# A change to a kernel

A Trainium2 kernel in raw Bass. Each change is traced through the code before it is run; then its result is given, and at the end why.

## The inputs

From the reference program:

~~~python
kernel_name = 'mk_adj_ffn_d1_adj_r2_e4d03a'
~~~

The reference program's inputs, by name, type and shape:

~~~text
x: float32 [16, 512, 256]
adj: float32 [16, 512, 512]
L0_gnn_W1: float32 [512, 256]
L0_gnn_b1: float32 [512]
L0_gnn_gamma: float32 [512]
L0_gnn_beta: float32 [512]
L0_gnn_W2: float32 [256, 512]
L0_gnn_b2: float32 [256]
L0_ffn_weight: float32 [256, 256]
~~~

## The kernel

This version passes the check below. Parts that the changes do not touch are left out, as marked.

~~~python
import concourse.bass as bass
from concourse import mybir
from concourse.alu_op_type import AluOpType as ALU
from contextlib import ExitStack
def adjacency_gnn_then_fp8_ffn(nc, x, adj, W1, b1, gamma, beta, W2, b2, ffn_w, out):
    FP32, FP16, BF16, U32 = mybir.dt.float32, mybir.dt.float16, mybir.dt.bfloat16, mybir.dt.uint32
    ACT = mybir.ActivationFunctionType
    AX = mybir.AxisListType
    ALL_REDUCE_MAX = bass.bass_isa.ReduceOp.max
    PART = 128
    G, C, D = x.shape
    F = W1.shape[0]
    TILES = C // PART
    DT = D // PART
    FT = F // PART
    assert (TILES, DT, FT) == (4, 2, 4) and G % 2 == 0 and G >= 6 and W2.shape == (D, F) and ffn_w.shape == (D, D)
    PAIRS = TILES // 2
    EPS = 1e-5
    FP8_MAX = 448.0
    AMAX_FLOOR = 1e-12
    SMALLEST = 1.2e-38
    M_SCALE = 64.0
    Z_DOWN = 1.0 / 16.0
    Z_SCALE = M_SCALE * Z_DOWN
    W_SCALE = 256.0
    X_DOWN = 1.0 / 16.0
    X_SCALE = W_SCALE * X_DOWN
    EXPONENT = 0x7F800000
    WEIGHT_FLOOR = 1e-30
    ROUND_FLOOR = 1.5 * 2.0 ** -6
    ROUND_SCALE = float(2 ** 20 - 1)
    W_PAD = 4
    U_STRIDE = D + 2
    x_dram = x.rearrange("g (p k) d -> g p k d", k=TILES)
    adj_dram = adj.rearrange("g (p k) e -> g p k e", k=TILES)
    out_dram = out.rearrange("g (p k) d -> g p k d", k=TILES)
    edge_w_dram = adj[:, 0, :]
    with ExitStack() as ctx:
        def sb(name, shape, dt):
            return ctx.enter_context(nc.sbuf_tensor(name, shape, dt))
        rows = sb("rows", [PART, 240], FP32)
        taken = [0]
        def small(*shape):
            size = 1
            for s in shape:
                size *= s
            at, taken[0] = taken[0], taken[0] + size
            part = rows[:, at:at + size]
            return part if len(shape) == 1 else part.rearrange("p (a b) -> p a b", b=shape[1])
        def sem(name):
            return ctx.enter_context(nc.semaphore(name))
        x1 = sb("x1", [PART, G, TILES, D], FP32)
# ... lines 53 to 55 left out
        w2_hi = sb("w2_hi", [PART, FT, D], FP16)
        w2_lo = sb("w2_lo", [PART, FT, D], FP16)
# ... lines 58 to 61 left out
        beta_col = sb("beta_col", [PART, FT], FP32)
        ident = sb("ident", [PART, PART], FP32)
# ... lines 64 to 69 left out
        adj_in = sb("adj_in", [PART, TILES, C], FP32)
        H = [sb(f"H{p}", [PART, TILES, C], FP16) for p in range(2)]
        HT = [sb(f"HT{p}", [PART, TILES, C], FP16) for p in range(2)]
        u = sb("u", [PART, TILES, D], FP32)
        u_hi = sb("u_hi", [PART, TILES, U_STRIDE], FP16)
        u_lo = sb("u_lo", [PART, TILES, D], FP16)
        m_hi = sb("m_hi", [PART, TILES, D], FP16)
        m_lo = sb("m_lo", [PART, TILES, D], FP16)
# ... lines 78 to 94 left out
        count64 = small(TILES)
        binv64 = small(TILES)
# ... lines 97 to 117 left out
        w_amax = small(4)
# ... lines 119 to 122 left out
        w_mul = small(4)
        dinv_mul = small(2)
        bias_mul = small(1)
        bias_col = small(DT)
# ... lines 127 to 131 left out
        w2T_raw = setup[:, 3072:4096].rearrange("p (k d) -> p k d", k=FT)
        w2g_raw = setup[:, 4096:5120].rearrange("p (k d) -> p k d", k=FT)
        edge_rows = setup[:, 5120:5632]
# ... lines 135 to 140 left out
        ffn_raw = setup[:, 7168:7680]
# ... lines 142 to 145 left out
        q_nat = [HT[p][:, 0:2, :].rearrange("p a b -> p (a b)").bitcast(BF16) for p in range(2)]
        qT = [HT[p][:, 2:4, :].bitcast(BF16) for p in range(2)]
        bank = [ctx.enter_context(nc.psum_tensor(f"bank{i}", [PART, 512], FP32)) for i in range(8)]
        p_banks = [bank[0], bank[1], bank[2], bank[0]]
        p2_banks = [bank[1], bank[2], bank[0], bank[1]]
        o_banks = [bank[2], bank[0], bank[1], bank[2]]
        t_banks = [bank[3], bank[4], bank[5], bank[3]]
# ... lines 153 to 159 left out
        x_in, adj_fetched = sem("x_in"), sem("adj_fetched")
        w1_in, w2_in, ffn_in, edge_in, vec_in = sem("w1_in"), sem("w2_in"), sem("ffn_in"), sem("edge_in"), sem("vec_in")
        ident_zero, ident_done, consts_done, ident16_done = sem("ident_zero"), sem("ident_done"), sem("consts_done"), sem("ident16_done")
        edge_rows_zero, edge_rows_T, setup_vec = sem("edge_rows_zero"), sem("edge_rows_T"), sem("setup_vec")
        w1_T, w2_T, bias_T = sem("w1_T"), sem("w2_T"), sem("bias_T")
        w1T_copied, w2T_copied = sem("w1T_copied"), sem("w2T_copied")
        amax_rows, amax_all, scales_done = sem("amax_rows"), sem("amax_all"), sem("scales_done")
        w2g_done, bias_col_psum, bias_col_done, bias_out = sem("w2g_done"), sem("bias_col_psum"), sem("bias_col_done"), sem("bias_out")
        w1_hi_done, w2_hi_done, weights_done, edge_w_done, bias_done = (
            sem("w1_hi_done"), sem("w2_hi_done"), sem("weights_done"), sem("edge_w_done"), sem("bias_done"))
# ... lines 170 to 174 left out
        H_done, HT_psum, HT_done, edge_w_copied = sem("H_done"), sem("HT_psum"), sem("HT_done"), sem("edge_w_copied")
        p_psum, binv_done, m_hi_done, m_lo_done = sem("p_psum"), sem("binv_done"), sem("m_hi_done"), sem("m_lo_done")
        z_psum, z_hi_done, z_lo_done = sem("z_psum"), sem("z_hi_done"), sem("z_lo_done")
        d_psum, dve_chain = sem("d_psum"), sem("dve_chain")
# ... lines 179 to 191 left out
        def wait(eng, semaphore, count):
            if isinstance(count, int) and count <= 0:
                return
            eng.wait_ge(semaphore, count)
        def run_steps(eng, step):
            for n in range(3):
                step(n, n % 2, n)
            with eng.Fori(3, G - 2, 2) as n:
                step(n, 1, None)
                step(n + 1, 0, None)
            for n in range(G - 1, G + 2):
                step(n, n % 2, n)
        def run_ffn_steps(eng, step):
            for n in range(2):
                step(n, n % 2, n)
            with eng.Fori(2, G - 3, 2) as n:
                step(n, 0, None)
                step(n + 1, 1, None)
            for n in range(G - 2, G + 2):
                step(n, n % 2, n)
        def first_order(at):
            if at == 1:
                return ((True, (0, 1, 2, 3)), (False, (0, 1, 2, 3)))
            return ((True, (0, 1, 2)), (False, (0, 1, 2)), (True, (3,)), (False, (3,)))
        def live(at, g_ahead):
            return at is None or 0 <= at + g_ahead < G
        @block.sync
        def _(sp):
            sp.dma_start(x1[:, 0, :, :], x_dram[0]).then_inc(x_in, 16)
            sp.dma_start(adj_in[:, :, :], adj_dram[0]).then_inc(adj_fetched, 16)
            sp.dma_start(w1_raw, W1.rearrange("(k p) d -> p k d", p=PART)).then_inc(w1_in, 16)
            sp.dma_start(w2_raw, W2.rearrange("(k p) f -> p k f", p=PART)).then_inc(w2_in, 16)
            sp.dma_start(ffn_raw.rearrange("p (k d) -> p k d", k=DT), ffn_w.rearrange("(k p) d -> p k d", p=PART)).then_inc(ffn_in, 16)
            def fetch(g):
                wait(sp, x_in, 16 * g)
                sp.dma_start(x1[:, bass.ds(g, 1), :, :], x_dram[bass.ds(g, 1)].rearrange("g p k d -> p g k d")).then_inc(x_in, 16)
                wait(sp, H_done, g)
                sp.dma_start(adj_in[:, :, :], adj_dram[bass.ds(g, 1)].rearrange("g p k e -> p (g k) e")).then_inc(adj_fetched, 16)
            with sp.Fori(1, G) as g:
                fetch(g)
            with sp.Fori(0, G) as g:
                sp.wait_ge(y_done, (g + 1) * PAIRS)
                sp.dma_start(out_dram[bass.ds(g, 1)].rearrange("g p k d -> p g k d"), x1[:, bass.ds(g, 1), :, :]).then_inc(out_stored, 16)
            sp.wait_ge(out_stored, 16 * G)
        @block.gpsimd
        def _(pool):
# ... lines 238 to 247 left out
            def x_inverse_std(g):
                pool.wait_ge(x_moments, g + 1)
                nc.gpsimd.tensor_tensor(x_var[:, :], x_mv[:, :, 1], eps_col[:, :], ALU.add).then_inc(x_var_done, 1)
                pool.wait_ge(x_var_done, g + 1)
                nc.gpsimd.tensor_tensor(x_rstd[:, :], x_var[:, :], minus_half[:, :], ALU.pow).then_inc(x_rstd_done, 1)
            def u_low(g):
                pool.wait_ge(u_hi_done, g + 1)
                wait(pool, p_psum, TILES * g)
                nc.gpsimd.tensor_tensor(u_lo[:, :, :], u[:, :, :], u_hi[:, :, 0:D], ALU.subtract).then_inc(u_lo_done, 1)
            def make_base(g):
                nc.gpsimd.tensor_tensor(u[:, :, :], u[:, :, :], b2_all[:, :].unsqueeze(1).to_broadcast([PART, TILES, D]), ALU.add).then_inc(base_half, 1)
                pool.wait_ge(base_half, g + 1)
                nc.gpsimd.tensor_tensor(pool_gate[:, :], eps_col[:, :], eps_col[:, :], ALU.add)
                base = x1[:, bass.ds(g, 1), :, :].rearrange("p g k d -> p (g k) d")
                nc.gpsimd.tensor_tensor(base, base, u[:, :, :], ALU.add).then_inc(base_done, 1)
            def fetch_edge_w(g):
                wait(pool, d_psum, g)
                nc.gpsimd.tensor_copy(edge_w_now[:, :, :], edge_w[:, :, bass.ds(g, 1), :].rearrange("p k g c -> p (k g) c")).then_inc(edge_w_copied, 1)
            def normalise_h(g):
                pool.wait_ge(sq_done, TILES * (g + 1))
                nc.gpsimd.tensor_tensor(h_var[:, :], h_sq[:, :], one_by_f[:, :], ALU.mult).then_inc(h_var_done, 1)
                pool.wait_ge(h_var_done, 2 * g + 1)
                nc.gpsimd.tensor_tensor(h_var[:, :], h_var[:, :], eps_col[:, :], ALU.add).then_inc(h_var_done, 1)
                pool.wait_ge(h_var_done, 2 * g + 2)
                nc.gpsimd.tensor_tensor(h_rstd[:, :], h_var[:, :], minus_half[:, :], ALU.pow).then_inc(h_rstd_done, 1)
                pool.wait_ge(h_rstd_done, g + 1)
                nc.gpsimd.tensor_tensor(h_shift[:, :], h_neg_mean[:, :], h_rstd[:, :], ALU.mult).then_inc(h_shift_done, 1)
                pool.wait_ge(h_shift_done, g + 1)
                nc.gpsimd.tensor_tensor(pool_gate[:, :], eps_col[:, :], eps_col[:, :], ALU.add)
                for t in (2, 3):
                    nc.gpsimd.tensor_scalar(h[:, t, :], h[:, t, :], h_rstd[:, t:t + 1], h_shift[:, t:t + 1], ALU.mult, ALU.add).then_inc(h_done_pool, 1)
            def v_inverse_std(g):
                pool.wait_ge(v_moments, g + 1)
                nc.gpsimd.tensor_tensor(v_var[:, :], v_mv[:, :, 1], eps_col[:, :], ALU.add).then_inc(v_var_done, 1)
                nc.gpsimd.tensor_scalar(v_neg_mean[:, :], v_mv[:, :, 0], -1.0, 0.0, ALU.mult, ALU.add).then_inc(v_var_done, 1)
                pool.wait_ge(v_var_done, 2 * (g + 1))
                nc.gpsimd.tensor_tensor(v_rstd[:, :], v_var[:, :], minus_half[:, :], ALU.pow).then_inc(v_rstd_done, 1)
                pool.wait_ge(v_rstd_done, g + 1)
                nc.gpsimd.tensor_tensor(v_shift[:, :], v_neg_mean[:, :], v_rstd[:, :], ALU.mult).then_inc(v_shift_done, 1)
# ... lines 287 to 295 left out
            def step(n, par, at):
# ... lines 297 to 303 left out
                if at == 0:
                    pool.wait_ge(w2T_copied, PAIRS)
                    nc.gpsimd.tensor_tensor(w2g_raw, w2T_raw, gamma_col[:, :].unsqueeze(2).to_broadcast([PART, FT, D]),
                                            ALU.mult).then_inc(w2g_done, 1)
                if live(at, 0):
                    normalise_h(n)
                if at == 0:
                    pool.wait_ge(amax_rows, 4)
                    nc.gpsimd.partition_all_reduce(w_amax_all[:, 1:4], w_amax[:, 1:4], PART, ALL_REDUCE_MAX).then_inc(amax_all, 1)
                    make_base(1)
                if live(at, -1):
                    v_inverse_std(n - 1)
            run_steps(pool, step)
            pool.wait_ge(row_amax_done, 1)
            nc.gpsimd.partition_all_reduce(ffn_scale[:, 1:2], ffn_scale[:, 0:1], PART, ALL_REDUCE_MAX).then_inc(all_amax_done, 1)
            def ffn_step(n, par, at):
                if live(at, 0):
                    pool.wait_ge(q_sum_done, n + 1)
                    wait(pool, qT_psum, n - 1)
                    nc.gpsimd.tensor_tensor(q_nat[par], q_sum[par], q_rounder[par], ALU.subtract).then_inc(q_done, 1)
            run_ffn_steps(pool, ffn_step)
        @block.scalar
        def _(act):
# ... lines 327 to 333 left out
            def u_high(g):
                act.wait_ge(u_done, TILES * (g + 1))
                wait(act, p_psum, TILES * g)
                nc.scalar.activation(u_hi[:, :, 0:D], u[:, :, :], ACT.Copy).then_inc(u_hi_done, 1)
# ... lines 338 to 341 left out
            def step(n, par, at):
                for is_m, tiles in first_order(at):
                    for j in tiles:
                        if is_m and live(at, 0):
                            act.wait_ge(binv_done, TILES * n + j + 1)
                            nc.scalar.activation(m_hi[:, j, :], p_banks[j][:, 0:D], ACT.Copy, scale=binv64[:, j:j + 1]).then_inc(m_hi_done, 1)
                        if not is_m and live(at, -1):
                            act.wait_ge(hT_psum, TILES * (n - 1) + j + 1)
                            nc.scalar.activation(hT_hi[:, j, :], t_banks[j][:, :], ACT.Copy).then_inc(hT_hi_done, 1)
                if at == 0:
                    act.wait_ge(scales_done, 1)
                    for k in range(DT):
                        nc.scalar.activation(w1_hi[:, k, :], w1T_raw[:, k, :], ACT.Copy, scale=w_mul[:, 0:1]).then_inc(w1_hi_done, 1)
                if at == 1:
                    act.wait_ge(scales_done, 2)
                    nc.scalar.activation(w2_hi[:, :, :], w2g_raw, ACT.Copy, scale=w_mul[:, 1:2]).then_inc(w2_hi_done, 1)
                if live(at, 0):
                    for k in range(DT):
                        act.wait_ge(z_psum, DT * n + k + 1)
                        nc.scalar.activation(z_hi[:, k, :], z_banks[k][:, :], ACT.Copy, scale=Z_DOWN).then_inc(z_hi_done, 1)
                if at == 0:
                    for q in range(PAIRS):
# ... lines 364 to 382 left out
                for is_m, t in ((True, 0), (True, 1), (False, 0), (True, 2), (False, 1), (True, 3), (False, 2), (False, 3)):
                    if (is_m, t) == (False, 0) and live(at, 0):
                        act.wait_ge(mean_done, n + 1)
                    if is_m and live(at, -1):
                        act.wait_ge(p2_psum, TILES * (n - 1) + t + 1)
                        nc.scalar.activation(m_hi[:, t, :], p2_banks[t][:, 0:D], ACT.Copy, scale=binv[1 - par][:, t:t + 1]).then_inc(m2_hi_done, 1)
                    if not is_m and live(at, 0):
                        nc.scalar.activation(squares[t], h[:, t, :], ACT.Square, bias=h_neg_mean[:, t:t + 1],
                                             accum_out=h_sq[:, t:t + 1]).then_inc(sq_done, 1)
                if live(at, 0):
                    act.wait_ge(h_shift_done, n + 1)
                    for t in range(2):
                        nc.scalar.activation(h[:, t, :], h[:, t, :], ACT.Identity,
                                             bias=h_shift[:, t:t + 1], scale=h_rstd[:, t:t + 1]).then_inc(h_done, 1)
            run_steps(act, step)
            act.wait_ge(ffn_scales_done, 1)
            def magnitude(g, par, first):
                if not first:
                    act.wait_ge(q_rounder_done, g - 1)
                nc.scalar.activation(q_abs[par], v[:, bass.ds(g, 1), :, :].rearrange("p g k d -> p (g k d)"), ACT.Abs,
                                     scale=ffn_scale[:, 4:5]).then_inc(q_abs_done, 1)
            magnitude(0, 0, True)
            magnitude(1, 1, True)
            def ffn_step(n, par, at):
                if live(at, 2):
                    magnitude(n + 2, par, False)
                if live(at, 0):
                    act.wait_ge(qT_psum, n + 1)
                    wait(act, y_psum, PAIRS * (n - 1))
                    nc.scalar.activation(qT[par], qT_banks[par][:, :].bitcast(BF16).rearrange("p (k c) -> p k c", k=DT),
                                         ACT.Copy).then_inc(qT_done, 1)
            run_ffn_steps(act, ffn_step)
        @block.vector
        def _(dve):
            chain = [0]
            def link(ins, k=1):
                chain[0] += k
                ins.then_inc(setup_vec, 1)
                dve.wait_ge(setup_vec, chain[0])
# ... lines 422 to 427 left out
            def x_statistics(g):
                dve.wait_ge(x_in, 16 * (g + 1))
                nc.vector.memset(dve_gate[:, 0:1], 0.0)
                for t in range(TILES):
                    nc.vector.bn_stats(x_six[:, t, :], x1[:, bass.ds(g, 1), t, :].rearrange("p g d -> p (g d)")).then_inc(x_six_done, 1)
                dve.wait_ge(x_six_done, TILES * (g + 1))
                nc.vector.memset(dve_gate[:, 1:2], 0.0)
                for t in range(TILES):
                    ins = nc.vector.bn_aggr(x_mv[:, t, :], x_six[:, t, :])
                ins.then_inc(x_moments, 1)
            def make_u(g):
                dve.wait_ge(x_rstd_done, g + 1)
                wait(dve, base_done, g)
                for t in range(TILES):
                    nc.vector.tensor_scalar(u[:, t, :], x1[:, bass.ds(g, 1), t, :].rearrange("p g d -> p (g d)"),
                                            x_mv[:, t, 0:1], x_rstd[:, t:t + 1], ALU.subtract, ALU.mult).then_inc(u_done, 1)
            def make_mask(g, par):
                dve.wait_ge(adj_fetched, 16 * (g + 1))
                nc.vector.tensor_scalar(H[par][:, :, :], adj_in[:, :, :], 0.0, None, ALU.not_equal).then_inc(H_done, 1)
            x_statistics(0)
            make_u(0)
            make_mask(0, 0)
            dve.wait_ge(edge_rows_T, 1)
            edge_psum = bank[7][:, :].rearrange("p (k c) -> p k c", k=TILES)[:, :, 0:G]
            link(nc.vector.tensor_copy(edge_cols, edge_psum))
            nc.vector.tensor_copy(edge_w[:, :, :, 0], edge_cols).then_inc(edge_w_done, 1)
            dve.wait_ge(edge_w_done, 1)
            link(nc.vector.tensor_tensor(edge_rest, edge_cols, edge_w[:, :, :, 0], ALU.subtract))
            nc.vector.tensor_copy(edge_w[:, :, :, 1], edge_rest).then_inc(edge_w_done, 1)
            dve.wait_ge(edge_w_done, 2)
            link(nc.vector.tensor_tensor(edge_rest2, edge_rest, edge_w[:, :, :, 1], ALU.subtract))
            nc.vector.tensor_copy(edge_w[:, :, :, 2], edge_rest2).then_inc(edge_w_done, 1)
            dve.wait_ge(w1_in, 16)
            nc.vector.tensor_reduce(w_amax[:, 0:1], w1_raw, AX.XY, ALU.max, apply_absolute_value=True).then_inc(amax_rows, 1)
            x_statistics(1)
            def scale_w1():
                dve.wait_ge(amax_all, 1)
                link(nc.vector.tensor_scalar(w_safe[:, 0:1], w_amax_all[:, 0:1], WEIGHT_FLOOR, None, ALU.max))
                link(nc.vector.tensor_scalar(w_pow2[:, 0:1].bitcast(U32), w_safe[:, 0:1].bitcast(U32), EXPONENT, None, ALU.bitwise_and))
                link(nc.vector.reciprocal(w_inv[:, 0:1], w_pow2[:, 0:1]))
                nc.vector.tensor_scalar(w_mul[:, 0:1], w_inv[:, 0:1], W_SCALE, None, ALU.mult).then_inc(scales_done, 1)
                link(nc.vector.tensor_scalar(dinv_mul[:, 0:1], w_pow2[:, 0:1], 1.0 / (Z_SCALE * W_SCALE), None, ALU.mult))
            def magnitudes():
                dve.wait_ge(w2g_done, 1)
                nc.vector.tensor_reduce(w_amax[:, 1:2], w2g_raw, AX.XY, ALU.max, apply_absolute_value=True).then_inc(amax_rows, 1)
                dve.wait_ge(ffn_in, 16)
                nc.vector.tensor_reduce(w_amax[:, 3:4], ffn_raw, AX.X, ALU.max, apply_absolute_value=True).then_inc(amax_rows, 1)
                link(nc.vector.tensor_reduce(w_amax[:, 2:3], bias_col[:, :], AX.X, ALU.max, apply_absolute_value=True))
                nc.vector.tensor_scalar(w_amax[:, 2:3], w_amax[:, 2:3], 1.0 / F, None, ALU.mult).then_inc(amax_rows, 1)
            def scale_w2():
                dve.wait_ge(amax_all, 2)
                link(nc.vector.tensor_tensor(w_safe[:, 1:2], w_amax_all[:, 1:2], w_amax_all[:, 2:3], ALU.max))
                link(nc.vector.tensor_scalar(w_safe[:, 1:2], w_safe[:, 1:2], WEIGHT_FLOOR, None, ALU.max))
                link(nc.vector.tensor_scalar(w_pow2[:, 1:2].bitcast(U32), w_safe[:, 1:2].bitcast(U32), EXPONENT, None, ALU.bitwise_and))
                link(nc.vector.reciprocal(w_inv[:, 1:2], w_pow2[:, 1:2]))
                nc.vector.tensor_scalar(w_mul[:, 1:2], w_inv[:, 1:2], W_SCALE, None, ALU.mult).then_inc(scales_done, 1)
                nc.vector.tensor_scalar(bias_mul[:, :], w_inv[:, 1:2], X_SCALE, None, ALU.mult)
                link(nc.vector.tensor_scalar(dinv_mul[:, 1:2], w_pow2[:, 1:2], 1.0 / X_SCALE, None, ALU.mult))
                nc.vector.tensor_scalar(dinv2[0][:, :], dinv[:, :], dinv_mul[:, 1:2], None, ALU.mult).then_inc(dinv2_done, 1)
                link(nc.vector.tensor_scalar(bias_f, bias_f, bias_mul[:, :], None, ALU.mult))
                link(nc.vector.tensor_copy(bias_hi_f, bias_f))
                link(nc.vector.tensor_tensor(bias_lo_f, bias_f, bias_hi_f, ALU.subtract))
                for q in range(PAIRS):
                    nc.vector.tensor_copy(bias_row[0:1, q, :], bias_hi_f[0:1, :]).then_inc(bias_done, 1)
                    nc.vector.tensor_copy(bias_row[32:33, q, :], bias_lo_f[32:33, :]).then_inc(bias_done, 1)
            def round_ffn_weight():
                link(nc.vector.tensor_scalar(w_safe[:, 3:4], w_amax_all[:, 3:4], AMAX_FLOOR, None, ALU.max))
                link(nc.vector.reciprocal(w_inv[:, 3:4], w_safe[:, 3:4]))
                link(nc.vector.tensor_scalar(w_mul[:, 3:4], w_inv[:, 3:4], FP8_MAX, None, ALU.mult))
                link(nc.vector.reciprocal(ffn_scale[:, 6:7], w_mul[:, 3:4]))
                link(nc.vector.tensor_scalar(wq_in, ffn_raw, w_mul[:, 3:4], None, ALU.mult))
                link(nc.vector.scalar_tensor_tensor(wq_rounder, wq_in, -1.0, wq_in, ALU.mult, ALU.max))
                link(nc.vector.tensor_scalar(wq_rounder, wq_rounder, ROUND_FLOOR, ROUND_SCALE, ALU.max, ALU.mult))
                link(nc.vector.tensor_tensor(wq_sum, wq_in, wq_rounder, ALU.add))
                link(nc.vector.tensor_tensor(wq[:, :, :].rearrange("p k d -> p (k d)"), wq_sum, wq_rounder, ALU.subtract))
            def step(n, par, at):
                def maskT_out(j):
                    dve.wait_ge(HT_psum, 2 * n + j + 1)
                    nc.vector.tensor_copy(HT[par][:, 2 * j:2 * j + 2, :].rearrange("p a c -> p (a c)"),
                                          ht_banks[j][:, :].bitcast(FP16)).then_inc(HT_done, 1)
                def m_low(j):
                    dve.wait_ge(m_hi_done, TILES * n + j + 1)
                    nc.vector.scalar_tensor_tensor(m_lo[:, j, :], p_banks[j][:, 0:D], binv64[:, j:j + 1], m_hi[:, j, :],
                                                   ALU.mult, ALU.subtract).then_inc(m_lo_done, 1)
                def h_low(t):
                    dve.wait_ge(hT_hi_done, TILES * (n - 1) + t + 1)
                    nc.vector.tensor_tensor(hT_lo[:, t, :], t_banks[t][:, :], hT_hi[:, t, :], ALU.subtract).then_inc(hT_lo_done, 1)
                def invert_count(j):
                    dve.wait_ge(p_psum, TILES * n + j + 1)
                    nc.vector.tensor_scalar(count64[:, j:j + 1], p_banks[j][:, D:D + 1], 1.0, 1.0 / M_SCALE, ALU.max, ALU.mult).then_inc(dve_chain, 1)
                    dve.wait_ge(dve_chain, 5 * n + j + 1)
                    nc.vector.reciprocal(binv64[:, j:j + 1], count64[:, j:j + 1]).then_inc(binv_done, 1)
                m_before_h = ((maskT_out, 0), (invert_count, 0), (invert_count, 1), (m_low, 0), (invert_count, 2), (m_low, 1), (m_low, 2))
                h_before_m = ((h_low, 0), (h_low, 1))
                m_last = ((invert_count, 3), (maskT_out, 1), (m_low, 3))
                h_last = ((h_low, 2), (h_low, 3))
                order = m_before_h + m_last + h_before_m + h_last if at == 1 else m_before_h + h_before_m + m_last + h_last
                for work, j in order:
                    if at == 1 and (work, j) == (h_low, 0):
                        scale_w2()
                    if live(at, -1 if work is h_low else 0):
                        work(j)
                if at == 0:
                    scale_w1()
                if at == 1:
                    dve.wait_ge(w2_hi_done, 1)
                    nc.vector.scalar_tensor_tensor(w2_lo[:, :, :], w2g_raw, w_mul[:, 1:2], w2_hi[:, :, :],
                                                   ALU.mult, ALU.subtract).then_inc(weights_done, 1)
                if at == G:
                    round_ffn_weight()
                if live(at, 0):
# ... lines 539 to 544 left out
                    for t in range(TILES):
                        ins = nc.vector.bn_aggr(v_mv[:, t, :], v_six[:, t, :])
                    ins.then_inc(v_moments, 1)
                if live(at, 1) and at != 0:
                    x_statistics(n + 1)
                if at == 0:
                    for k in range(DT):
                        dve.wait_ge(w1_hi_done, k + 1)
                        nc.vector.scalar_tensor_tensor(w1_lo[:, k, :], w1T_raw[:, k, :], w_mul[:, 0:1], w1_hi[:, k, :],
                                                       ALU.mult, ALU.subtract).then_inc(weights_done, 1)
                if live(at, 0):
                    for k in range(DT):
                        dve.wait_ge(z_hi_done, DT * n + k + 1)
                        nc.vector.scalar_tensor_tensor(z_lo[:, k, :], z_banks[k][:, :], Z_DOWN, z_hi[:, k, :],
                                                       ALU.mult, ALU.subtract).then_inc(z_lo_done, 1)
                if live(at, 1):
                    make_u(n + 1)
                if live(at, 0):
                    dve.wait_ge(d_psum, n + 1)
                    nc.vector.tensor_reduce(deg[:, :], d_bank[:, 0:TILES * W_PAD].rearrange("p (k c) -> p k c", c=W_PAD), AX.X, ALU.add).then_inc(deg_steps, 1)
                    dve.wait_ge(deg_steps, 4 * n + 1)
                    nc.vector.tensor_scalar(deg_pos[:, :], deg[:, :], 0.0, None, ALU.is_gt)
# ... lines 567 to 584 left out
                if live(at, 0):
                    dve.wait_ge(dinv1_done, n + 1)
                    if at == 0:
                        dve.wait_ge(vec_in, 64)
                    for t in range(TILES):
                        if at == 0 and t == 2:
                            dve.wait_ge(bias_col_psum, 1)
                            nc.vector.tensor_copy(bias_col[:, :], bank[0][:, 0:DT]).then_inc(bias_col_done, 1)
                        dve.wait_ge(a_psum, TILES * n + t + 1)
                        nc.vector.scalar_tensor_tensor(h[:, t, :], a_banks[t][:, :], dinv1[:, t:t + 1], b1_all[:, :],
                                                       ALU.mult, ALU.add).then_inc(a_done, 1)
                    dve.wait_ge(relu_done, TILES * (n + 1))
                    nc.vector.tensor_scalar(h_neg_mean[:, :], h_sum[:, :], -1.0 / F, None, ALU.mult).then_inc(mean_done, 1)
                if live(at, -1):
                    for t in range(TILES):
                        dve.wait_ge(m2_hi_done, TILES * (n - 1) + t + 1)
                        nc.vector.scalar_tensor_tensor(m_lo[:, t, :], p2_banks[t][:, 0:D], binv[1 - par][:, t:t + 1], m_hi[:, t, :],
                                                       ALU.mult, ALU.subtract).then_inc(m2_lo_done, 1)
                if live(at, 1):
                    make_mask(n + 1, 1 - par)
                if at == 0:
                    dve.wait_ge(bias_T, 1)
                    nc.vector.tensor_copy(bias_f, bank[0][:, D:2 * D]).then_inc(bias_out, 1)
                    magnitudes()
                if live(at, -1):
                    dve.wait_ge(base_done, n)
                    dve.wait_ge(dinv2_done, n)
# ... lines 612 to 632 left out
            def rounder(g, par):
                dve.wait_ge(q_abs_done, g + 1)
                nc.vector.tensor_scalar(q_rounder[par], q_abs[par], ROUND_FLOOR, ROUND_SCALE, ALU.max, ALU.mult).then_inc(q_rounder_done, 1)
# ... lines 636 to 652 left out
        def _(pe):
            pe.wait_ge(ident_done, 1)
            pe.wait_ge(edge_in, 16)
            for k in range(TILES):
                ins = nc.tensor.transpose(bank[7][:, PART * k:PART * (k + 1)], edge_rows[:, PART * k:PART * (k + 1)], ident[:, :])
            ins.then_inc(edge_rows_T, 1)
            pe.wait_ge(w1_in, 16)
            for k in range(DT):
# ... lines 661 to 665 left out
            def step(n, par, at):
                mask, maskT, old_mask, old_maskT = H[par], HT[par], H[1 - par], HT[1 - par]
                if live(at, 0):
                    pe.wait_ge(H_done, n + 1)
                    wait(pe, deg_steps, 4 * n - 3)
                    if at == 0:
                        pe.wait_ge(edge_w_done, 3)
                    for j in range(2):
                        for e in range(2):
                            for t in range(TILES):
# ... lines 676 to 680 left out
                    if at == 1:
                        pe.wait_ge(bias_out, 1)
                def edge_sums(j):
                    if j < 3:
                        wait(pe, x1_done, TILES * (n - 2) + j + 2)
                    else:
                        pe.wait_ge(m_lo_done, TILES * n + 1)
                    for k in range(TILES):
                        nc.tensor.matmul(p_banks[j][:, 0:D + 1], mask[:, k, PART * j:PART * (j + 1)], u_hi[:, k, 0:D + 1],
                                         start=(k == 0), stop=False)
                        ins = nc.tensor.matmul(p_banks[j][:, 0:D], mask[:, k, PART * j:PART * (j + 1)], u_lo[:, k, :],
                                               start=False, stop=(k == TILES - 1))
                    ins.then_inc(p_psum, 1)
                def transpose_h(t):
                    pe.wait_ge((h_done, h_done_pool)[t // 2], 2 * (n - 1) + t % 2 + 1)
                    if t == 3:
                        pe.wait_ge(hT_lo_done, TILES * (n - 1) + 1)
                    for k in range(FT):
                        ins = nc.tensor.transpose(t_banks[t][:, PART * k:PART * (k + 1)], h[:, t, PART * k:PART * (k + 1)], ident[:, :])
                    ins.then_inc(hT_psum, 1)
# ... lines 701 to 755 left out
                if live(at, 0):
                    if at == 0:
                        pe.wait_ge(weights_done, DT)
                    pe.wait_ge(z_lo_done, DT * (n + 1))
                    for t in range(TILES):
                        if at == 0 and t == 2:
                            pe.wait_ge(vec_in, 64)
                            pe.wait_ge(w2T_copied, PAIRS)
                            pe.wait_ge(m_lo_done, TILES)
                            for o in range(DT):
                                for f in range(FT):
                                    ins = nc.tensor.matmul(bank[0][:, o:o + 1], w2T_raw[:, f, PART * o:PART * (o + 1)], beta_col[:, f:f + 1],
                                                           start=(f == 0), stop=(f == FT - 1))
                            ins.then_inc(bias_col_psum, 1)
                        if at == 0 and t == 3:
                            pe.wait_ge(bias_col_done, 1)
                            for o in range(DT):
                                ins = nc.tensor.matmul(bank[0][:, D + PART * o:D + PART * (o + 1)], bias_col[:, o:o + 1].to_broadcast([PART, PART]),
                                                       ident[:, :], start=True, stop=True)
                            ins.then_inc(bias_T, 1)
                        if t in (1, 2):
                            wait(pe, xw_lo_done, PAIRS * (n - 1) + t)
                        if t == 3:
                            pe.wait_ge(a_done, TILES * n + 1)
# ... lines 780 to 782 left out
                            nc.tensor.matmul(a_banks[t][:, :], hi, w1_lo[:, k, :], start=False, stop=False)
                            ins = nc.tensor.matmul(a_banks[t][:, :], lo, w1_hi[:, k, :], start=False, stop=(k == DT - 1))
                        ins.then_inc(a_psum, 1)
                if live(at, -1):
                    pe.wait_ge(xw_lo_done, PAIRS * n)
                    for j in range(TILES):
                        if j < 3:
# ... lines 790 to 819 left out
            def transpose_q(g, par):
                pe.wait_ge(q_done, g + 1)
                for k in range(DT):
                    for t in range(TILES):
                        ins = nc.tensor.transpose(qT_banks[par][:, :].bitcast(BF16)[:, C * k + PART * t:C * k + PART * (t + 1)],
                                                  q_nat[par][:, D * t + PART * k:D * t + PART * (k + 1)], ident_bf[:, :])
                ins.then_inc(qT_psum, 1)
            def ffn_step(n, par, at):
                if live(at, 0):
                    transpose_q(n, par)
                    pe.wait_ge(qT_done, n + 1)
                    for q in range(PAIRS):
                        wait(pe, y_done, PAIRS * (n - 2) + q + 1)
                        for tt in range(2):
                            t = 2 * q + tt
                            for k in range(DT):
                                ins = nc.tensor.matmul(y_banks[par][q][:, D * tt:D * (tt + 1)], qT[par][:, k, PART * t:PART * (t + 1)], wq[:, k, :],
                                                       start=(k == 0), stop=(k == DT - 1))
                        ins.then_inc(y_psum, 1)
            pe.wait_ge(x1_done, TILES * G)
            run_ffn_steps(pe, ffn_step)
_INS = ["x", "adj", "L0_gnn_W1", "L0_gnn_b1", "L0_gnn_gamma", "L0_gnn_beta", "L0_gnn_W2", "L0_gnn_b2", "L0_ffn_weight"]
def kernel(**inputs):
# ... lines 843 to 848 left out
    for name in _INS:
        a = _np.ascontiguousarray(inputs[name])
        arrays[f"in_{name}_dram"] = a
        args.append(nc.dram_tensor(f"in_{name}_dram", a.shape, _mybir.dt.from_np(a.dtype), kind="ExternalInput").ap())
    shape = arrays["in_x_dram"].shape
    args.append(nc.dram_tensor("out_0_dram", shape, _mybir.dt.float32, kind="ExternalOutput").ap())
# ... lines 855 to 858 left out
~~~

## The check

Each version is built for the chip and then run in the instruction-level simulator with its race detector on. The run must end, and the outputs must be finite and agree with the reference within bounds. A version can fail by a data race, a semaphore race, a deadlock, NaN or inf, wrong values, a read of memory that it has not written, or a refusal by the build. The simulator fills memory that was never written with NaN and refuses most reads of bytes that still belong to an earlier tile. The race detector takes semaphore waits and drains, with what follows from them, as order. Queue order serves between TensorE's matmuls and transposes, except in the row-tile case below; on another engine it does not order a compute instruction's write after an earlier compute instruction's read, whatever the distance. It also counts as data races, when nothing orders them, two engines on one PSUM bank and 32-partition quadrant, reads included; two matmuls from different row tiles of one tiling mode into one bank and quadrant; and two Pool instructions in which different Q7 cores both read or both write the same 16 partitions, the cores being counted from each operand's start partition. A wait on an engine's compute instruction covers its earlier compute instructions. Most reads of SBUF or PSUM bytes last written under another tensor's name are refused, padding included.

## Change 1, to the kernel above

~~~diff
--- before.py
+++ after.py
@@ -146,7 +146,8 @@
         q_nat = [HT[p][:, 0:2, :].rearrange("p a b -> p (a b)").bitcast(BF16) for p in range(2)]
         qT = [HT[p][:, 2:4, :].bitcast(BF16) for p in range(2)]
         bank = [ctx.enter_context(nc.psum_tensor(f"bank{i}", [PART, 512], FP32)) for i in range(8)]
-        p_banks = [bank[0], bank[1], bank[2], bank[0]]
+        def p_bank(j, at):
+            return bank[7] if (j, at) == (3, 1) else bank[j % 3]
         p2_banks = [bank[1], bank[2], bank[0], bank[1]]
         o_banks = [bank[2], bank[0], bank[1], bank[2]]
         t_banks = [bank[3], bank[4], bank[5], bank[3]]
@@ -217,18 +218,22 @@
             return at is None or 0 <= at + g_ahead < G
         @block.sync
         def _(sp):
-            sp.dma_start(x1[:, 0, :, :], x_dram[0]).then_inc(x_in, 16)
-            sp.dma_start(adj_in[:, :, :], adj_dram[0]).then_inc(adj_fetched, 16)
+            def fetch_x(g):
+                wait(sp, x_in, 16 * g)
+                sp.dma_start(x1[:, bass.ds(g, 1), :, :], x_dram[bass.ds(g, 1)].rearrange("g p k d -> p g k d")).then_inc(x_in, 16)
+            def fetch_adj(g):
+                wait(sp, H_done, g)
+                sp.dma_start(adj_in[:, :, :], adj_dram[bass.ds(g, 1)].rearrange("g p k e -> p (g k) e")).then_inc(adj_fetched, 16)
+            fetch_x(0)
+            fetch_adj(0)
             sp.dma_start(w1_raw, W1.rearrange("(k p) d -> p k d", p=PART)).then_inc(w1_in, 16)
+            fetch_x(1)
             sp.dma_start(w2_raw, W2.rearrange("(k p) f -> p k f", p=PART)).then_inc(w2_in, 16)
             sp.dma_start(ffn_raw.rearrange("p (k d) -> p k d", k=DT), ffn_w.rearrange("(k p) d -> p k d", p=PART)).then_inc(ffn_in, 16)
-            def fetch(g):
-                wait(sp, x_in, 16 * g)
-                sp.dma_start(x1[:, bass.ds(g, 1), :, :], x_dram[bass.ds(g, 1)].rearrange("g p k d -> p g k d")).then_inc(x_in, 16)
-                wait(sp, H_done, g)
-                sp.dma_start(adj_in[:, :, :], adj_dram[bass.ds(g, 1)].rearrange("g p k e -> p (g k) e")).then_inc(adj_fetched, 16)
-            with sp.Fori(1, G) as g:
-                fetch(g)
+            with sp.Fori(1, G - 1) as g:
+                fetch_adj(g)
+                fetch_x(g + 1)
+            fetch_adj(G - 1)
             with sp.Fori(0, G) as g:
                 sp.wait_ge(y_done, (g + 1) * PAIRS)
                 sp.dma_start(out_dram[bass.ds(g, 1)].rearrange("g p k d -> p g k d"), x1[:, bass.ds(g, 1), :, :]).then_inc(out_stored, 16)
@@ -305,11 +310,11 @@
                     pool.wait_ge(w2T_copied, PAIRS)
                     nc.gpsimd.tensor_tensor(w2g_raw, w2T_raw, gamma_col[:, :].unsqueeze(2).to_broadcast([PART, FT, D]),
                                             ALU.mult).then_inc(w2g_done, 1)
-                if live(at, 0):
-                    normalise_h(n)
-                if at == 0:
                     pool.wait_ge(amax_rows, 4)
                     nc.gpsimd.partition_all_reduce(w_amax_all[:, 1:4], w_amax[:, 1:4], PART, ALL_REDUCE_MAX).then_inc(amax_all, 1)
+                if live(at, 0):
+                    normalise_h(n)
+                if at == 0:
                     make_base(1)
                 if live(at, -1):
                     v_inverse_std(n - 1)
@@ -344,7 +349,7 @@
                     for j in tiles:
                         if is_m and live(at, 0):
                             act.wait_ge(binv_done, TILES * n + j + 1)
-                            nc.scalar.activation(m_hi[:, j, :], p_banks[j][:, 0:D], ACT.Copy, scale=binv64[:, j:j + 1]).then_inc(m_hi_done, 1)
+                            nc.scalar.activation(m_hi[:, j, :], p_bank(j, at)[:, 0:D], ACT.Copy, scale=binv64[:, j:j + 1]).then_inc(m_hi_done, 1)
                         if not is_m and live(at, -1):
                             act.wait_ge(hT_psum, TILES * (n - 1) + j + 1)
                             nc.scalar.activation(hT_hi[:, j, :], t_banks[j][:, :], ACT.Copy).then_inc(hT_hi_done, 1)
@@ -352,9 +357,6 @@
                     act.wait_ge(scales_done, 1)
                     for k in range(DT):
                         nc.scalar.activation(w1_hi[:, k, :], w1T_raw[:, k, :], ACT.Copy, scale=w_mul[:, 0:1]).then_inc(w1_hi_done, 1)
-                if at == 1:
-                    act.wait_ge(scales_done, 2)
-                    nc.scalar.activation(w2_hi[:, :, :], w2g_raw, ACT.Copy, scale=w_mul[:, 1:2]).then_inc(w2_hi_done, 1)
                 if live(at, 0):
                     for k in range(DT):
                         act.wait_ge(z_psum, DT * n + k + 1)
@@ -389,6 +391,9 @@
                     if not is_m and live(at, 0):
                         nc.scalar.activation(squares[t], h[:, t, :], ACT.Square, bias=h_neg_mean[:, t:t + 1],
                                              accum_out=h_sq[:, t:t + 1]).then_inc(sq_done, 1)
+                if at == 0:
+                    act.wait_ge(scales_done, 2)
+                    nc.scalar.activation(w2_hi[:, :, :], w2g_raw, ACT.Copy, scale=w_mul[:, 1:2]).then_inc(w2_hi_done, 1)
                 if live(at, 0):
                     act.wait_ge(h_shift_done, n + 1)
                     for t in range(2):
@@ -448,7 +453,7 @@
             make_u(0)
             make_mask(0, 0)
             dve.wait_ge(edge_rows_T, 1)
-            edge_psum = bank[7][:, :].rearrange("p (k c) -> p k c", k=TILES)[:, :, 0:G]
+            edge_psum = bank[2][:, :].rearrange("p (k c) -> p k c", k=TILES)[:, :, 0:G]
             link(nc.vector.tensor_copy(edge_cols, edge_psum))
             nc.vector.tensor_copy(edge_w[:, :, :, 0], edge_cols).then_inc(edge_w_done, 1)
             dve.wait_ge(edge_w_done, 1)
@@ -459,7 +464,6 @@
             nc.vector.tensor_copy(edge_w[:, :, :, 2], edge_rest2).then_inc(edge_w_done, 1)
             dve.wait_ge(w1_in, 16)
             nc.vector.tensor_reduce(w_amax[:, 0:1], w1_raw, AX.XY, ALU.max, apply_absolute_value=True).then_inc(amax_rows, 1)
-            x_statistics(1)
             def scale_w1():
                 dve.wait_ge(amax_all, 1)
                 link(nc.vector.tensor_scalar(w_safe[:, 0:1], w_amax_all[:, 0:1], WEIGHT_FLOOR, None, ALU.max))
@@ -470,8 +474,7 @@
             def magnitudes():
                 dve.wait_ge(w2g_done, 1)
                 nc.vector.tensor_reduce(w_amax[:, 1:2], w2g_raw, AX.XY, ALU.max, apply_absolute_value=True).then_inc(amax_rows, 1)
-                dve.wait_ge(ffn_in, 16)
-                nc.vector.tensor_reduce(w_amax[:, 3:4], ffn_raw, AX.X, ALU.max, apply_absolute_value=True).then_inc(amax_rows, 1)
+                dve.wait_ge(bias_col_done, 1)
                 link(nc.vector.tensor_reduce(w_amax[:, 2:3], bias_col[:, :], AX.X, ALU.max, apply_absolute_value=True))
                 nc.vector.tensor_scalar(w_amax[:, 2:3], w_amax[:, 2:3], 1.0 / F, None, ALU.mult).then_inc(amax_rows, 1)
             def scale_w2():
@@ -507,14 +510,14 @@
                                           ht_banks[j][:, :].bitcast(FP16)).then_inc(HT_done, 1)
                 def m_low(j):
                     dve.wait_ge(m_hi_done, TILES * n + j + 1)
-                    nc.vector.scalar_tensor_tensor(m_lo[:, j, :], p_banks[j][:, 0:D], binv64[:, j:j + 1], m_hi[:, j, :],
+                    nc.vector.scalar_tensor_tensor(m_lo[:, j, :], p_bank(j, at)[:, 0:D], binv64[:, j:j + 1], m_hi[:, j, :],
                                                    ALU.mult, ALU.subtract).then_inc(m_lo_done, 1)
                 def h_low(t):
                     dve.wait_ge(hT_hi_done, TILES * (n - 1) + t + 1)
                     nc.vector.tensor_tensor(hT_lo[:, t, :], t_banks[t][:, :], hT_hi[:, t, :], ALU.subtract).then_inc(hT_lo_done, 1)
                 def invert_count(j):
                     dve.wait_ge(p_psum, TILES * n + j + 1)
-                    nc.vector.tensor_scalar(count64[:, j:j + 1], p_banks[j][:, D:D + 1], 1.0, 1.0 / M_SCALE, ALU.max, ALU.mult).then_inc(dve_chain, 1)
+                    nc.vector.tensor_scalar(count64[:, j:j + 1], p_bank(j, at)[:, D:D + 1], 1.0, 1.0 / M_SCALE, ALU.max, ALU.mult).then_inc(dve_chain, 1)
                     dve.wait_ge(dve_chain, 5 * n + j + 1)
                     nc.vector.reciprocal(binv64[:, j:j + 1], count64[:, j:j + 1]).then_inc(binv_done, 1)
                 m_before_h = ((maskT_out, 0), (invert_count, 0), (invert_count, 1), (m_low, 0), (invert_count, 2), (m_low, 1), (m_low, 2))
@@ -523,16 +526,10 @@
                 h_last = ((h_low, 2), (h_low, 3))
                 order = m_before_h + m_last + h_before_m + h_last if at == 1 else m_before_h + h_before_m + m_last + h_last
                 for work, j in order:
-                    if at == 1 and (work, j) == (h_low, 0):
-                        scale_w2()
                     if live(at, -1 if work is h_low else 0):
                         work(j)
                 if at == 0:
                     scale_w1()
-                if at == 1:
-                    dve.wait_ge(w2_hi_done, 1)
-                    nc.vector.scalar_tensor_tensor(w2_lo[:, :, :], w2g_raw, w_mul[:, 1:2], w2_hi[:, :, :],
-                                                   ALU.mult, ALU.subtract).then_inc(weights_done, 1)
                 if at == G:
                     round_ffn_weight()
                 if live(at, 0):
@@ -545,9 +542,11 @@
                     for t in range(TILES):
                         ins = nc.vector.bn_aggr(v_mv[:, t, :], v_six[:, t, :])
                     ins.then_inc(v_moments, 1)
-                if live(at, 1) and at != 0:
+                if live(at, 1):
                     x_statistics(n + 1)
                 if at == 0:
+                    dve.wait_ge(ffn_in, 16)
+                    nc.vector.tensor_reduce(w_amax[:, 3:4], ffn_raw, AX.X, ALU.max, apply_absolute_value=True).then_inc(amax_rows, 1)
                     for k in range(DT):
                         dve.wait_ge(w1_hi_done, k + 1)
                         nc.vector.scalar_tensor_tensor(w1_lo[:, k, :], w1T_raw[:, k, :], w_mul[:, 0:1], w1_hi[:, k, :],
@@ -559,6 +558,8 @@
                                                        ALU.mult, ALU.subtract).then_inc(z_lo_done, 1)
                 if live(at, 1):
                     make_u(n + 1)
+                if at == 0:
+                    make_mask(1, 1)
                 if live(at, 0):
                     dve.wait_ge(d_psum, n + 1)
                     nc.vector.tensor_reduce(deg[:, :], d_bank[:, 0:TILES * W_PAD].rearrange("p (k c) -> p k c", c=W_PAD), AX.X, ALU.add).then_inc(deg_steps, 1)
@@ -587,25 +588,30 @@
                     if at == 0:
                         dve.wait_ge(vec_in, 64)
                     for t in range(TILES):
-                        if at == 0 and t == 2:
-                            dve.wait_ge(bias_col_psum, 1)
-                            nc.vector.tensor_copy(bias_col[:, :], bank[0][:, 0:DT]).then_inc(bias_col_done, 1)
                         dve.wait_ge(a_psum, TILES * n + t + 1)
                         nc.vector.scalar_tensor_tensor(h[:, t, :], a_banks[t][:, :], dinv1[:, t:t + 1], b1_all[:, :],
                                                        ALU.mult, ALU.add).then_inc(a_done, 1)
                     dve.wait_ge(relu_done, TILES * (n + 1))
                     nc.vector.tensor_scalar(h_neg_mean[:, :], h_sum[:, :], -1.0 / F, None, ALU.mult).then_inc(mean_done, 1)
+                if at == 0:
+                    dve.wait_ge(bias_col_psum, 1)
+                    nc.vector.tensor_copy(bias_col[:, :], bank[0][:, 0:DT]).then_inc(bias_col_done, 1)
                 if live(at, -1):
                     for t in range(TILES):
                         dve.wait_ge(m2_hi_done, TILES * (n - 1) + t + 1)
                         nc.vector.scalar_tensor_tensor(m_lo[:, t, :], p2_banks[t][:, 0:D], binv[1 - par][:, t:t + 1], m_hi[:, t, :],
                                                        ALU.mult, ALU.subtract).then_inc(m2_lo_done, 1)
-                if live(at, 1):
+                if live(at, 1) and at != 0:
                     make_mask(n + 1, 1 - par)
                 if at == 0:
+                    magnitudes()
                     dve.wait_ge(bias_T, 1)
                     nc.vector.tensor_copy(bias_f, bank[0][:, D:2 * D]).then_inc(bias_out, 1)
-                    magnitudes()
+                    dve.wait_ge(bias_out, 1)
+                    scale_w2()
+                    dve.wait_ge(w2_hi_done, 1)
+                    nc.vector.scalar_tensor_tensor(w2_lo[:, :, :], w2g_raw, w_mul[:, 1:2], w2_hi[:, :, :],
+                                                   ALU.mult, ALU.subtract).then_inc(weights_done, 1)
                 if live(at, -1):
                     dve.wait_ge(base_done, n)
                     dve.wait_ge(dinv2_done, n)
@@ -654,7 +660,7 @@
             pe.wait_ge(ident_done, 1)
             pe.wait_ge(edge_in, 16)
             for k in range(TILES):
-                ins = nc.tensor.transpose(bank[7][:, PART * k:PART * (k + 1)], edge_rows[:, PART * k:PART * (k + 1)], ident[:, :])
+                ins = nc.tensor.transpose(bank[2][:, PART * k:PART * (k + 1)], edge_rows[:, PART * k:PART * (k + 1)], ident[:, :])
             ins.then_inc(edge_rows_T, 1)
             pe.wait_ge(w1_in, 16)
             for k in range(DT):
@@ -668,8 +674,6 @@
                 if live(at, 0):
                     pe.wait_ge(H_done, n + 1)
                     wait(pe, deg_steps, 4 * n - 3)
-                    if at == 0:
-                        pe.wait_ge(edge_w_done, 3)
                     for j in range(2):
                         for e in range(2):
                             for t in range(TILES):
@@ -681,14 +685,18 @@
                     if at == 1:
                         pe.wait_ge(bias_out, 1)
                 def edge_sums(j):
+                    if at == 0 and j == 2:
+                        pe.wait_ge(edge_w_done, 3)
                     if j < 3:
                         wait(pe, x1_done, TILES * (n - 2) + j + 2)
+                    elif at == 1:
+                        pe.wait_ge(HT_done, 2 * (n + 1))
                     else:
                         pe.wait_ge(m_lo_done, TILES * n + 1)
                     for k in range(TILES):
-                        nc.tensor.matmul(p_banks[j][:, 0:D + 1], mask[:, k, PART * j:PART * (j + 1)], u_hi[:, k, 0:D + 1],
+                        nc.tensor.matmul(p_bank(j, at)[:, 0:D + 1], mask[:, k, PART * j:PART * (j + 1)], u_hi[:, k, 0:D + 1],
                                          start=(k == 0), stop=False)
-                        ins = nc.tensor.matmul(p_banks[j][:, 0:D], mask[:, k, PART * j:PART * (j + 1)], u_lo[:, k, :],
+                        ins = nc.tensor.matmul(p_bank(j, at)[:, 0:D], mask[:, k, PART * j:PART * (j + 1)], u_lo[:, k, :],
                                                start=False, stop=(k == TILES - 1))
                     ins.then_inc(p_psum, 1)
                 def transpose_h(t):
@@ -758,21 +766,6 @@
                         pe.wait_ge(weights_done, DT)
                     pe.wait_ge(z_lo_done, DT * (n + 1))
                     for t in range(TILES):
-                        if at == 0 and t == 2:
-                            pe.wait_ge(vec_in, 64)
-                            pe.wait_ge(w2T_copied, PAIRS)
-                            pe.wait_ge(m_lo_done, TILES)
-                            for o in range(DT):
-                                for f in range(FT):
-                                    ins = nc.tensor.matmul(bank[0][:, o:o + 1], w2T_raw[:, f, PART * o:PART * (o + 1)], beta_col[:, f:f + 1],
-                                                           start=(f == 0), stop=(f == FT - 1))
-                            ins.then_inc(bias_col_psum, 1)
-                        if at == 0 and t == 3:
-                            pe.wait_ge(bias_col_done, 1)
-                            for o in range(DT):
-                                ins = nc.tensor.matmul(bank[0][:, D + PART * o:D + PART * (o + 1)], bias_col[:, o:o + 1].to_broadcast([PART, PART]),
-                                                       ident[:, :], start=True, stop=True)
-                            ins.then_inc(bias_T, 1)
                         if t in (1, 2):
                             wait(pe, xw_lo_done, PAIRS * (n - 1) + t)
                         if t == 3:
@@ -783,6 +776,19 @@
                             nc.tensor.matmul(a_banks[t][:, :], hi, w1_lo[:, k, :], start=False, stop=False)
                             ins = nc.tensor.matmul(a_banks[t][:, :], lo, w1_hi[:, k, :], start=False, stop=(k == DT - 1))
                         ins.then_inc(a_psum, 1)
+                if at == 0:
+                    pe.wait_ge(vec_in, 64)
+                    pe.wait_ge(w2T_copied, PAIRS)
+                    for o in range(DT):
+                        for f in range(FT):
+                            ins = nc.tensor.matmul(bank[0][:, o:o + 1], w2T_raw[:, f, PART * o:PART * (o + 1)], beta_col[:, f:f + 1],
+                                                   start=(f == 0), stop=(f == FT - 1))
+                    ins.then_inc(bias_col_psum, 1)
+                    pe.wait_ge(bias_col_done, 1)
+                    for o in range(DT):
+                        ins = nc.tensor.matmul(bank[0][:, D + PART * o:D + PART * (o + 1)], bias_col[:, o:o + 1].to_broadcast([PART, PART]),
+                                               ident[:, :], start=True, stop=True)
+                    ins.then_inc(bias_T, 1)
                 if live(at, -1):
                     pe.wait_ge(xw_lo_done, PAIRS * n)
                     for j in range(TILES):
~~~

### Trace

1. The diff, hunk by hunk.
   - `p_banks` becomes `p_bank(j, at)`: bank[7] for (3, 1), otherwise bank[j % 3].
   - The sync block splits into `fetch_x` and `fetch_adj`; x of graph 1 is fetched before W2 (x_in, adj_fetched, H_done).
   - Pool: the second all-reduce (amax_rows 4, amax_all) moves ahead of `normalise_h(0)`.
   - ACT: m_hi reads `p_bank(j, at)`; the w2_hi write moves from step 1 to step 0, after the squares.
   - DVE setup: the edge transposes are read from bank[2]; `x_statistics(1)` leaves the setup.
   - `magnitudes`: the ffn reduction leaves and a bias_col_done wait enters.
   - DVE step: `p_bank` in m_low and invert_count; scale_w2 and w2_lo leave step 1; `x_statistics(n + 1)` also runs at 0; the ffn reduction, `make_mask(1, 1)`, bias_col, magnitudes, scale_w2 and w2_lo land in step 0.
   - PE: the edge transposes go to bank[2]; the edge_w_done wait moves to `edge_sums(2)`; `edge_sums(3)` at step 1 waits on HT_done in place of m_lo_done; the bias matmuls move after the a matmuls and lose the wait `m_lo_done, TILES`.

2. Sync block. Is any fetch lost or reordered harmfully? `fetch_x(0)` and `fetch_adj(0)` skip their waits, because count 0 returns early. `fetch_x(1)` waits x_in 16. The loop runs g = 1 to G-2: `fetch_adj(1)` waits H_done 1, `fetch_x(2)` waits x_in 32, and the last trip is `fetch_adj(G-2)`, `fetch_x(G-1)`; then `fetch_adj(G-1)`. Every graph is fetched once. Each x DMA waits out the one before it, so two never share x_in in flight. Each adjacency DMA waits for the mask that read adj_in, and that mask itself waited for the preceding adjacency DMA. This hunk holds.

3. Bank[2] for the edge rows. DVE reads it in `link(nc.vector.tensor_copy(edge_cols, edge_psum))` after edge_rows_T 1. `edge_sums(2)` at step 0 writes bank[2] after `pe.wait_ge(edge_w_done, 3)`, and the third increment comes after that linked copy on DVE. The read is covered. Other setup users of bank[2] are in left-out lines, and nothing is concluded from them.

4. Bias block on PE without `m_lo_done, TILES`. It writes bank[0], which `p_bank(3, 0)` used in step 0. Is the read by m_low(3) finished? PE waits `z_lo_done, DT * (n + 1)` = 2 earlier in the step; z_lo follows m_low(3) on DVE, and m_low(3) waited m_hi_done 4. The wait on z_lo covers both readers. The second half waits bias_col_done 1, so the DVE read of columns 0 to 1 ends before the ident matmuls write the bank. Step 1 keeps `pe.wait_ge(bias_out, 1)` before its edge sums. These accesses are ordered.

5. The step 0 chain across engines: could it be a cycle? DVE runs the h writes, mean, bias_col, then magnitudes. The w2g_done wait needs Pool, whose w2g instruction precedes its `amax_rows, 4` wait. amax_rows counts W1 = 1, ffn = 2, w2g = 3, bias = 4, all on DVE and in that order. Pool then gives amax_all 2. DVE next waits bias_T (PE, after bias_col_done), then scale_w2 gives scales_done 2. ACT, after its squares, waits scales_done 2 and writes w2_hi; DVE takes w2_hi_done 1. The squares need mean_done 1, which is earlier on DVE. `normalise_h(0)` on Pool comes after the all-reduce and needs sq_done 4, which ACT gives before its scales wait. No loop appears. The place of the first all-reduce and of `x_inverse_std(1)` on Pool is left out, so their order against the moved `x_statistics(1)` cannot be checked.

6. scale_w2 reads dinv at step 0. The degree work on DVE comes earlier in the same step, partly left out; `dve.wait_ge(dinv1_done, n + 1)` stands before the h loop. dinv still belongs to graph 0. bias_f is written, followed by `dve.wait_ge(bias_out, 1)`, before it is scaled in place. The read after write has a semaphore.

7. `make_mask(1, 1)` writes H[1] during step 0. Step 0's PE uses `mask = H[0]`, and old_mask belongs to work that is not live at 0. adj_fetched 32 needs H_done 1, given in the setup. The mask comes before the step's deg wait, with no reader of H[1] yet. This is fine.

8. `edge_sums(3)` at step 1 with bank[7]. The new wait is `pe.wait_ge(HT_done, 2 * (n + 1))`; `run_steps` calls step(1, 1, 1), so the count is 4. Who increments HT_done? The printed increment is in maskT_out, once for j = 0 and once for j = 1: step 0 ends at 2, and step 1 adds 3 and 4. The passing constants agree with that: HT_psum is waited as 2n + j + 1, two per step.

9. When does maskT_out(1) of step 1 run? At 1 the order is `m_before_h + m_last + h_before_m + h_last`. m_before_h starts with (maskT_out, 0), which gives HT_done 3, then invert_count 0, 1, 2 and m_low 0, 1, 2. m_last, untouched by the diff, is `((invert_count, 3), (maskT_out, 1), (m_low, 3))`. So invert_count(3) comes before maskT_out(1) on DVE.

10. What does invert_count(3) wait for? `dve.wait_ge(p_psum, TILES * n + j + 1)` = 8 at n = 1. p_psum reaches 8 only at the end of `edge_sums(3)` of step 1: four tiles in step 0, then 5, 6, 7 for j = 0, 1, 2, and 8 for j = 3. `edge_sums(3)` waits for HT_done 4 before its first matmul.

11. The cycle: DVE stands at p_psum 8 before maskT_out(1); PE stands at HT_done 4 before `edge_sums(3)`. Each needs the other's next instruction. Could the old wait have formed the same loop? It was m_lo_done 4n + 1 = 5, given by m_low(0), which stands in m_before_h ahead of invert_count(3); so the old version proceeded. Could ACT free either one? ACT's m_hi for j = 3 waits binv_done 8, which invert_count(3) itself provides. A left-out HT_done increment would have to supply the fourth count before maskT_out(1); two copies per step fit the counts, so no such surplus is indicated.

12. Does anything fail earlier? Steps 2 to 7 showed no race in step 0. The bank[7] access never happens, since its wait is not met. The stop is independent of schedule: both engines' waits lie in program order. Forecast: the run enters step 1 and stops with DVE waiting on p_psum and PE on HT_done, a deadlock. What remains open is confined to left-out lines.

Verdict before the run: it deadlocks (chance of passing: 4 in 100).

### Result

The version deadlocked.

~~~text
DeadlockException: Deadlock detected!
simulate(): machine quiescent with 62 timeline(s) still parked — deadlock:
  core 0 I-1144: parked on SemWait { wait: SyncWait { sync_type: semaphore, id: 148, ant_name: Some("p_psum"), wait_mode: sem_ge_imm, wait_value: Some(8), wait_reg: None }, receive_overhead_ns: 7 }
  core 0 I-172: parked on SemWait { wait: SyncWait { sync_type: semaphore, id: 136, ant_name: Some("x_moments"), wait_mode: sem_ge_imm, wait_value: Some(3), wait_reg: None }, receive_overhead_ns: 35 }
[cut]
~~~

## Trying a fix

Step 11 found it: I-1144, parked on p_psum 8, is the wait of invert_count(3); HT_done 4 lies behind it. The rest is cut. The repair must copy mask half 1 earlier at step 1; bank[7] likely needs the HT_done wait. Beside maskT_out(0), edge_sums(3) need not await m_low.

~~~diff
--- before.py
+++ after.py
@@ -521,7 +521,9 @@
                     dve.wait_ge(dve_chain, 5 * n + j + 1)
                     nc.vector.reciprocal(binv64[:, j:j + 1], count64[:, j:j + 1]).then_inc(binv_done, 1)
-                m_before_h = ((maskT_out, 0), (invert_count, 0), (invert_count, 1), (m_low, 0), (invert_count, 2), (m_low, 1), (m_low, 2))
+                second_half = ((maskT_out, 1),)
+                m_before_h = ((maskT_out, 0),) + (second_half if at == 1 else ()) + (
+                    (invert_count, 0), (invert_count, 1), (m_low, 0), (invert_count, 2), (m_low, 1), (m_low, 2))
                 h_before_m = ((h_low, 0), (h_low, 1))
-                m_last = ((invert_count, 3), (maskT_out, 1), (m_low, 3))
+                m_last = ((invert_count, 3),) + (() if at == 1 else second_half) + ((m_low, 3),)
                 h_last = ((h_low, 2), (h_low, 3))
                 order = m_before_h + m_last + h_before_m + h_last if at == 1 else m_before_h + h_before_m + m_last + h_last
~~~

At step 1 DVE now brings HT_done to 4 before any p_psum wait. The copy needs only HT_psum 4, which PE likely gives at the start of its step, ahead of the edge sums. Counts stay at two copies per step. The risk is a left-out user of bank[7] or of HT[1], or a later wait that relied on HT_done following invert_count(3), which the stop had hidden. The printed lines show none, so a pass is likelier than not. Chance of passing: 80 in 100.

The patched version passed the check.

The pass confirms that the loop over HT_done and p_psum is gone; the version was not run on a chip. The patch cures the fault and leaves the wait on HT_done and the use of bank[7] in place. At step 1 the counts and `m_low` now queue behind the second mask copy. Any place ahead of `(invert_count, 3)` would break the loop. What bank[7] needs and when PE gives HT_psum 4 were guesses at left-out lines.

## Why change 1 failed

A wait can be met only if nothing queued ahead of its increment depends on the work that the wait holds back. This comes from the wait order of the code. In the passing kernel the fourth edge sum waited `m_lo_done, TILES * n + 1`, given by `m_low(0)` ahead of `invert_count(3)`, so the late second copy was harmless. A chip would hang too: the Trainium skill's page Debugging Trainium Hangs lists an unsatisfiable set of semaphore waits as a cause.

The trace in hindsight. Steps 8 to 11 decided it, and they hold.

Step 5's count of amax_rows holds too: W1, ffn, w2g and bias raise it to 4 in that order, all on the Vector queue.

Steps 3, 5, 6 and 11 met left-out lines that they could not check: other bank[2] users, Pool's first all-reduce, the dinv work, and an unseen HT_done increment. The stop on p_psum settles the last. The pass of the patched version settles the others for the simulator.

To carry over. When a change makes one engine wait on a different increment of another, list what that other engine waits for before giving it, and check that none of those waits needs the work now held back.
